# A change to a kernel

A Trainium2 kernel in raw Bass. Each change is traced through the code before it is run; then its result is given, and at the end why.

## The inputs

The reference program's inputs, by name, type and shape:

~~~text
x: float32 [3125, 128]
src: int32 [100000]
dst: int32 [100000]
edge_type_200: int32 [100000]
edge_weight1: float32 [100000, 1]
L0_gnn_V1: float32 [8, 128, 128]
L0_gnn_comp1: float32 [200, 8]
L0_gnn_loop1: float32 [128, 128]
L0_gnn_bias1: float32 [128]
L0_gnn_V2: float32 [8, 128, 128]
L0_gnn_comp2: float32 [200, 8]
L0_gnn_loop2: float32 [128, 128]
L0_gnn_bias2: float32 [128]
L1_gnn_W1: float32 [128, 128]
L1_gnn_b1: float32 [128]
L1_gnn_W2: float32 [128, 128]
L1_gnn_b2: float32 [128]
~~~

## The kernel

This version passes the check below. Parts that the changes do not touch are left out, as marked.

~~~python
from contextlib import ExitStack
import concourse.bass as bass
import numpy as np
from concourse import mybir
ALU = mybir.AluOpType
ACT = mybir.ActivationFunctionType
AX = mybir.AxisListType
F32, F16, BF16, I32, U8 = mybir.dt.float32, mybir.dt.float16, mybir.dt.bfloat16, mybir.dt.int32, mybir.dt.uint8
P = 128
N, D, E, R, NB = 3125, 128, 100000, 200, 8
GROUPS = -(-N // P)
LAST_ROWS = N - (GROUPS - 1) * P
TILES = 784
# ... lines 14 to 16 left out
QUAD = 4
# ... lines 18 to 30 left out
CHUNK = 8
# ... lines 32 to 34 left out
CPG = 4
NODES = P // CPG
SRC_BLOCKS = GROUPS
TW = 7
MAX_AT = NODES - 1
# ... lines 40 to 42 left out
KEYS = SRC_BLOCKS * TW
HALF = CHUNK // 2
HALVES = CHUNKS * 2
HALF_MAX_AT = 13
# ... lines 47 to 49 left out
WORDS, AT_BITS, EDGE_AT, HALF_BITS, HALF_EDGE_AT = 4, 5, 20, 4, 16
# ... lines 51 to 56 left out
COEF_RING = 8
ET = 8
ET_CHUNKS = TILES // ET
RH = R // 2
# ... lines 61 to 63 left out
def after(eng, sem, value):
    if isinstance(value, int) and value <= 0:
        return
    eng.wait_ge(sem, value)
# ... lines 68 to 71 left out
class Chain:
    def __init__(self, eng, sem, base=0):
        self.eng, self.sem, self.at, self.count = eng, sem, base, 0
    def link(self, ins):
        self.at, self.count = self.at + 1, self.count + 1
        ins.then_inc(self.sem, 1)
        self.eng.wait_ge(self.sem, self.at)
def semaphore(nc, t, ctx, name):
    if t.second_branch and t.numbers:
        return ctx.enter_context(nc.semaphore(name, num=t.numbers.pop()))
    made = ctx.enter_context(nc.semaphore(name))
    if t.first_branch:
        t.numbers.append(made.num)
    return made
def flat(ap):
    return ap.rearrange("p a b -> p (a b)")
# ... lines 88 to 91 left out
def prepare(nc, io, t):
    x, src, dst, norm = io["x"], io["src"], io["dst"], io["edge_weight1"]
    with ExitStack() as ctx:
        sb = lambda n, s, d: ctx.enter_context(nc.sbuf_tensor("pre_" + n, s, d))
        sem = lambda n: ctx.enter_context(nc.semaphore("pre_" + n))
# ... lines 97 to 112 left out
        comp = sb("comp", [RH, 2, 2 * NB], F32)
        rest = sb("rest", [RH, 2, 2 * NB], F32)
        raw_type, type_byte = sb("raw_type", [TYPE_ROWS, TYPE_COLS], I32), sb("type_byte", [TYPE_ROWS, TYPE_COLS], U8)
        ps = lambda n: ctx.enter_context(nc.psum_tensor("pre_" + n, [P, 512], F32))
# ... lines 117 to 128 left out
        rows = (E - full) // P
# ... lines 130 to 167 left out
        def _(act):
# ... lines 169 to 171 left out
            def relu(c):
                act.wait_ge(scale_ready, c + 1)
                for g in range(c * XG, (c + 1) * XG):
                    ins = nc.scalar.activation(t.H[:, g, :], t.X[:, g, :], ACT.Relu, bias=shift[:, g:g + 1],
                                               scale=rstd[:, g:g + 1])
# ... lines 177 to 185 left out
            nc.scalar.activation(type_byte[:, :], raw_type[:, :], ACT.Copy).then_inc(type_ready, 1)
            for out, pair, done in ((t.dst, ps_dst, dst_t), (t.norm, ps_norm, norm_t)):
                act.wait_ge(done, 1)
                nc.scalar.activation(out[:, 0:4 * P], pair[0][:, :], ACT.Copy).then_inc(columns_kept, 1)
                nc.scalar.activation(out[:, 4 * P:TILES], pair[1][:, 0:TILES - 4 * P], ACT.Copy).then_inc(columns_kept, 1)
        @block.gpsimd
        def _(pool):
# ... lines 193 to 209 left out
            g.tensor_copy(t.ident16[:, :], t.ident[:, :]).then_inc(consts_set, 1)
# ... lines 211 to 252 left out
        def _(dve):
            v = nc.vector
            k = Chain(dve, ve)
            def finish_scale(c):
# ... lines 257 to 259 left out
                v.scalar_tensor_tensor(out=shift[:, cols], in0=mv[:, cols, 0], scalar=-1.0, in1=rstd[:, cols],
                                       op0=ALU.mult, op1=ALU.mult).then_inc(scale_ready, 1)
            for c in range(GROUPS // XG):
# ... lines 263 to 270 left out
                v.tensor_scalar(rstd[:, c * XG:(c + 1) * XG], mv[:, c * XG:(c + 1) * XG, 1], EPS, None, ALU.add).then_inc(var_ready, 1)
# ... lines 272 to 281 left out
            v.tensor_tensor(diag[0][:, :, :], t.ident[:, :].unsqueeze(1).to_broadcast(cols),
                            t_min[:, :].unsqueeze(2).to_broadcast(cols), ALU.mult).then_inc(low_ready, 1)
# ... lines 284 to 287 left out
            v.tensor_tensor(diag[1][:, :, :], t.ident[:, :].unsqueeze(1).to_broadcast(cols),
                            t_max[:, :].unsqueeze(2).to_broadcast(cols), ALU.mult).then_inc(high_ready, 1)
# ... lines 290 to 361 left out
            v.scalar_tensor_tensor(out=wrong[:, f * CHUNKS:f * CHUNKS + HALVES], in0=high_h[:, :, HALF - 1], scalar=float(1 - TW),
                                   in1=n0_h[:, :, HALF - 1], op0=ALU.add, op1=ALU.is_ge)
            v.scalar_tensor_tensor(out=flags(f + 2, HALVES - 1), in0=half_begin[:, 1:HALVES], scalar=float(-HN),
                                   in1=half_begin[:, 0:HALVES - 1], op0=ALU.add, op1=ALU.is_gt)
            v.tensor_tensor(wrong[:, (f + 4) * CHUNKS:(f + 4) * CHUNKS + CHUNKS - 1], high_c[:, 0:CHUNKS - 1, HALF - 2],
                            half_begin.rearrange("p (c h) -> p c h", h=2)[:, 0:CHUNKS - 1, 1], ALU.is_ge)
            k.link(v.tensor_single_scalar(wrong[:, (f + 5) * CHUNKS - 1:(f + 5) * CHUNKS], half_begin[:, HALVES - 1:HALVES],
                                          float(N - HN), ALU.is_lt))
# ... lines 370 to 375 stand in the diff
            k.link(v.tensor_tensor(rest[:, :, :], rest[:, :, :], t.comp[:, :, 1, :], ALU.subtract))
            k.link(v.tensor_copy(t.comp[:, :, 2, :], rest[:, :, :]))
class Coefficients:
    def __init__(self, nc, io, t, ctx, name):
        self.nc, self.io, self.t = nc, io, t
        sem = lambda n: semaphore(nc, t, ctx, f"{name}_{n}")
        self.etype = ctx.enter_context(nc.sbuf_tensor(f"{name}_types", [RH, 2, ET * P], U8))
        self.onehot = ctx.enter_context(nc.sbuf_tensor(f"{name}_onehot", [RH, 2, 2, ET * P], BF16))
        self.ps = ctx.enter_context(nc.psum_tensor(f"{name}_ps", [P, 512], F32))
        self.etype_in = [sem(f"types_in{s}") for s in range(4)]
        self.summed, self.sum_ready = ctx.enter_context(nc.sbuf_tensor(f"{name}_summed", [P, ET, 2 * NB], F32)), sem("sum_ready")
        self.onehot_ready, self.product_done, self.coef_ready = sem("onehot_ready"), sem("product_done"), sem("coef_ready")
    def load(self, eng, m, s):
        after(eng, self.onehot_ready, m - 1)
        count = ET * P if not isinstance(m, int) else min(ET * P, E - m * ET * P)
        rows = self.t.types_dram.rearrange("(a n) -> a n", a=1)
        eng.dma_start(self.etype[:, s % 2, 0:count], rows[:, bass.ds(m * ET * P, count)].to_broadcast([RH, count]))\
           .then_inc(self.etype_in[s], 16)
    def make_onehot(self, eng, m, quarter_m, s):
        after(eng, self.product_done, m - 1)
        eng.wait_ge(self.etype_in[s], (quarter_m + 1) * 16)
        for h in range(2):
            ins = self.nc.vector.tensor_scalar(self.onehot[:, s % 2, h, :], self.etype[:, s % 2, :], self.t.type_id[0:RH, h:h + 1],
                                               None, ALU.is_equal)
        ins.then_inc(self.onehot_ready, 1)
    def multiply(self, eng, m, s):
        after(eng, self.coef_ready, m)
        eng.wait_ge(self.onehot_ready, m + 1)
        for e in range(ET):
            for h in range(2):
                ins = self.nc.tensor.matmul(self.ps[:, e * 6 * NB:(e + 1) * 6 * NB], self.onehot[:, s, h, e * P:(e + 1) * P],
                                            flat(self.t.comp[:, h, :, :]), start=(h == 0), stop=(h == 1))
        ins.then_inc(self.product_done, 1)
    def scale(self, eng, m, slot=None):
        eng.wait_ge(self.product_done, m + 1)
        self.nc.vector.tensor_reduce(self.summed[:, :, :], self.ps[:, 0:ET * 6 * NB].rearrange("p (e c n) -> p e n c", c=3, n=2 * NB),
                                     AX.X, ALU.add).then_inc(self.sum_ready, 1)
        eng.wait_ge(self.sum_ready, m + 1)
        for l in range(2):
# ... lines 415 to 420 stand in the diff
    def __init__(self, nc, t, ctx, name, layer, whole=True):
        self.nc, self.t, self.layer, self.in_chunks = nc, t, layer, not whole
        sb = lambda n, s, d: ctx.enter_context(nc.sbuf_tensor(f"{name}_{n}", s, d))
        sem = lambda n: semaphore(nc, t, ctx, f"{name}_{n}")
        self.sem_passed = sem("passed")
        self.ZT = sb("ZT", [P, NB, P], F32) if whole else None
        self.h_stage, self.hT = sb("h_stage", [P, P], F32), sb("hT", [P, P], F32)
        self.ps_h = ctx.enter_context(nc.psum_tensor(f"{name}_ps_h", [P, 512], F32))
        self.ps_o = self.ps_h[:, 3 * P:4 * P] if layer == 0 and not whole else ctx.enter_context(nc.psum_tensor(f"{name}_ps_o", [P, 512], F32))
        self.ps_last = self.ps_o
        self.staged, self.turned, self.hT_ready = sem("staged"), sem("turned"), sem("hT_ready")
        self.out_done, self.h_new, self.rows_out = sem("out_done"), sem("h_new"), sem("rows_out")
        if layer == 1:
            self.xs, self.r = (sb("xs", [P, P], F32), sb("r", [P, P], F32)) if whole else (t.norm[:, P:2 * P], t.norm[:, 2 * P:3 * P])
            self.hp = sb("hp", [P, P], F32) if whole else t.norm[:, 3 * P:4 * P]
            self.hn = sb("hn", [P, P], F32) if whole else t.norm[:, 4 * P:5 * P]
            self.parts, self.hnT = sb("parts", [P, 3, P], BF16), sb("hnT", [P, P], F32)
            self.stats, self.mv, self.roots = sb("stats", [P, 6], F32), sb("mv", [P, 2], F32), sb("roots", [P, 2], F32)
            self.xs_ready, self.xs_kept, self.var_ready, self.sd_ready = sem("xs_ready"), sem("xs_kept"), sem("var_ready"), sem("sd_ready")
            self.hn_ready, self.hn_turned, self.hnT_ready = sem("hn_ready"), sem("hn_turned"), sem("hnT_ready")
            self.w1_done, self.parts_ready, self.parts_kept = sem("w1_done"), sem("parts_ready"), sem("parts_kept")
            self.chain = sem("chain")
    def bank(self, g):
        return self.ps_last if is_group(g, GROUPS - 1) else self.ps_o
    def hold(self, act, sem, value):
        if isinstance(value, int) and value <= 0:
            return
        act.wait_ge(sem, value)
        act.sem_inc(self.sem_passed, 1)
    def act_stage(self, act, g):
        self.hold(act, self.turned, g)
        self.nc.scalar.activation(self.h_stage[:, :], one(self.t.H, g), ACT.Copy).then_inc(self.staged, 1)
    def act_hT(self, act, g):
        self.hold(act, self.out_done, g)
        self.hold(act, self.turned, g + 1)
        self.nc.scalar.activation(self.hT[:, :], self.ps_h[:, 0:P], ACT.Copy).then_inc(self.hT_ready, 1)
    def pe_turn(self, pe, g):
        after(pe, self.hT_ready, g)
        pe.wait_ge(self.staged, g + 1)
        self.nc.tensor.transpose(self.ps_h[:, 0:P], self.h_stage[:, :], self.t.ident[:, :]).then_inc(self.turned, 1)
# ... lines 461 to 470 left out
    def pe_out_last(self, pe, ZT, ready, count):
        t, m, bank, g = self.t, self.nc.tensor, self.bank(GROUPS - 1), GROUPS - 1
# ... lines 473 to 475 left out
        pe.wait_ge(ready, count)
# ... lines 477 to 479 left out
    def pe_turn_new(self, pe, g):
        pe.wait_ge(self.hn_ready, g + 1)
        self.nc.tensor.transpose(self.ps_h[:, P:2 * P], self.hn[:, :], self.t.ident[:, :]).then_inc(self.hn_turned, 1)
# ... lines 483 to 490 left out
    def act_x(self, act, g):
        self.hold(act, self.xs_ready, g + 1)
        self.nc.scalar.activation(one(self.t.X, g), self.xs[:, :], ACT.Copy).then_inc(self.xs_kept, 1)
        self.hold(act, self.var_ready, g + 1)
        self.nc.scalar.activation(self.roots[:, :], self.roots[:, :], ACT.Sqrt).then_inc(self.sd_ready, 1)
    def act_hnT(self, act, g):
        self.hold(act, self.w1_done, g)
        self.hold(act, self.hn_turned, g + 1)
        self.nc.scalar.activation(self.hnT[:, :], self.ps_h[:, P:2 * P], ACT.Copy).then_inc(self.hnT_ready, 1)
    def act_parts(self, act, g, rows_dram=None):
        t, s = self.t, self.nc.scalar
        self.hold(act, self.parts_ready, g + 1)
        if rows_dram is not None:
            s.activation(one(t.HP[0], g), self.hp[:, :], ACT.Copy).then_inc(self.parts_kept, 1)
        out = t.S[0][:, bass.ds(g, 1), :, :].rearrange("p a b c -> p (a b) c")
        s.activation(out, self.parts[:, :, :], ACT.Copy).then_inc(self.parts_kept, 1)
# ... lines 507 to 509 left out
    def dve_x(self, dve, g):
# ... lines 511 to 514 left out
        v.tensor_tensor(self.xs[:, :], self.bank(g)[:, 0:P], one(t.X, g), ALU.add).then_inc(self.xs_ready, 1)
# ... lines 516 to 520 left out
        v.tensor_scalar(self.roots[:, 1:2], t.deg[:, bass.ds(g, 1)], 1.0, None, ALU.add).then_inc(self.var_ready, 1)
# ... lines 522 to 540 left out
def relational_layer(nc, io, t, layer, rows_in, rows_out):
    name = f"rel{layer}"
    with ExitStack() as ctx:
        sb = lambda n, s, d: ctx.enter_context(nc.sbuf_tensor(f"{name}_{n}", s, d))
        sem = lambda n: semaphore(nc, t, ctx, f"{name}_{n}")
        ps = lambda n: ctx.enter_context(nc.psum_tensor(f"{name}_{n}", [P, 512], F32))
# ... lines 547 to 549 left out
        fin = Finish(nc, t, ctx, name, layer, whole=False)
# ... lines 551 to 560 left out
        if layer == 0:
            M = [sb(f"M{i}", [P, CHUNK, KEYS], BF16) for i in range(2)]
            lo = [sb(f"lo{i}", [P, CHUNK, P], BF16) for i in range(2)]
            A = [sb(f"A{i}", [P, SRC_BLOCKS, ZW], F16) for i in range(2)]
            ps_a = [ps("ps_a0"), ps("ps_a1")]
# ... lines 566 to 572 stand in the diff
            early_in, row_in = [sem(f"early_in{s}") for s in range(2)], sem("root_row_in")
            early_done, early_kept = sem("early_done"), sem("early_kept")
            root_row = sb("root_row", [P, QUAD * P], F32)
            roots, roots_t = t.norm[:, 5 * P:5 * P + GROUPS], t.norm[0:GROUPS, 0:P]
            plus_ready, root_ready, roots_turned, roots_kept, roots_out = (sem(n) for n in ("plus_ready", "root_ready", "roots_turned", "roots_kept", "roots_out"))
            sources, ps_p = SOURCES, [ps("ps_p0"), t.carried[0]]
# ... lines 579 to 586 left out
        AHEAD = 6
        LEAD = 4
        def hold(eng, s, value):
            if isinstance(value, int) and value <= 0:
                return
            eng.wait_ge(s, value)
            eng.sem_inc(passed, 1)
# ... lines 594 to 606 left out
        def makes(g, j):
            return layer == 0 and not (isinstance(g, int) and g * CPG + j + AHEAD >= ET_CHUNKS)
# ... lines 609 to 628 left out
        def landings(half, s, late=False):
            if layer == 1 and late:
                return PICKED // 2 * (gathers(s) * 16) + (half - PICKED // 2) * (CHUNK * 16)
            if layer == 0 and s % 2 == 1:
                return half * (CHUNK * 16) if isinstance(half, int) and half < 3 else half * (gathers(s) * 16) + 2 * 16
            return half * (gathers(s) * 16)
        @block.gpsimd
        def _(pool):
            g_ = nc.gpsimd
            def stage(which, c):
                n = (2, 2, 4)[which] * CHUNK
                g_.tensor_copy(idx[which][:, :], t.idx[:, bass.ds(c * CHUNK, n)]).then_inc(idx_ready, 1)
# ... lines 641 to 647 stand in the diff
                c = m * SLOTS_RING + s
                hold(pool, edges_done, c - LEAD)
# ... lines 650 to 656 left out
                for i in range(gathers(s, late)):
                    if isinstance(c, int) and c * CHUNK + i >= GATHERED:
                        break
                    if i == HALF:
                        half_way(c)
                    n = start * CHUNK + i
                    g_.indirect_dma_start(ring[:, s * CHUNK + i, :], None, rows_in,
                                          bass.IndirectOffsetOnAxis(ap=idx[which][:, n:n + 1], axis=0)).then_inc(landed, 16)
# ... lines 665 to 671 stand in the diff
                    hold(pool, picked, 2 * c - 4)
                elif c >= 4:
                    hold(pool, picked if c == 4 else edges_done, 2 if c == 4 else c - 4)
            for c in range(FIRST_TILES // CHUNK if layer == 0 else 0, SLOTS_RING):
# ... lines 676 to 679 left out
                for i in range(c * CHUNK, c * CHUNK + (CHUNK if layer == 0 and c < 4 else gathers(c))):
                    if i % HALF == 0:
# ... lines 682 to 693 left out
        if layer == 0:
            @block.sync
            def _(sp):
                for m in range(AHEAD):
                    co.load(sp, m, m % 4)
                def load_sources(g, j):
                    k, s = number(g + 1, j), j // 2
                    after(sp, pick_ready, 2 * k - 2)
                    rows = io["src"].rearrange("(a n) -> a n", a=1)
                    sp.dma_start(src_row[s][:, :], rows[:, bass.ds((g * CPG + (CPG + j)) * (CHUNK * P) + (CHUNK - 1) * P, P)].to_broadcast([P, P]))\
                      .then_inc(src_in[s], 16)
                def store_slab(q, parity):
                    sp.dma_start(t.A_dram[bass.ds(q, 1), :, :].rearrange("a p (b n) -> (a p) b n", n=P),
                                 A[parity][:, :, MARGIN:MARGIN + P]).then_inc(a_out, 16)
                def group(g, parity):
                    for j in range(chunks_of(g)):
# ... lines 710 to 713 left out
                        if j == 1 and not is_group(g, 0):
                            sp.wait_ge(a_kept, (g * CPG + 1) * 2)
# ... lines 716 to 720 left out
        else:
            @block.sync
            def _(sp):
                def load_sources(k, s):
                    after(sp, pick_ready, 2 * (k - (SOURCES - 1)))
                    rows = io["src"].rearrange("(a n) -> a n", a=1)
# ... lines 727 to 762 left out
        def _(dve):
# ... lines 764 to 772 left out
            def match_nodes(c, s):
                shape = [P, CHUNK, TW]
                v.tensor_tensor(match[s], t.rel[:, bass.ds(c * CHUNK, CHUNK)].unsqueeze(2).to_broadcast(shape),
                                nodes.unsqueeze(1).to_broadcast(shape), ALU.is_equal).then_inc(match_ready, 1)
            def build_lo(c, s):
                after(dve, m_free, c)
                shape = [P, CHUNK, P]
                v.tensor_tensor(lo[s][:, :, :], lows.unsqueeze(1).to_broadcast(shape),
                                t.src_lo[:, bass.ds(c * CHUNK, CHUNK)].unsqueeze(2).to_broadcast(shape), ALU.is_equal)
            def build_keys(c, s):
                shape = [P, CHUNK, KEYS]
                v.tensor_tensor(M[s][:, :, :], keys.unsqueeze(1).to_broadcast(shape),
                                t.key[:, bass.ds(c * CHUNK, CHUNK)].unsqueeze(2).to_broadcast(shape), ALU.is_equal).then_inc(m_ready, 1)
            def weigh(c, s, slot=0):
                after(dve, edges_done, c - 1)
                if layer == 0:
                    dve.wait_ge(co.coef_ready, c + 1)
                dve.wait_ge(match_ready, c + 1)
                shape = [P, CHUNK, NB, TW]
                first = slot * CHUNK if layer == 0 else c * CHUNK
                v.tensor_tensor(C[s][:, :, :, :], match[s].unsqueeze(2).to_broadcast(shape),
                                t.coef[layer][:, bass.ds(first, CHUNK), :].unsqueeze(3).to_broadcast(shape), ALU.mult).then_inc(c_ready, 1)
# ... lines 795 to 803 left out
            def make_pick(c, s, turn, halves=(0, 1)):
                for h in halves:
# ... lines 806 to 809 left out
                    shape = [P, n, P]
                    v.tensor_tensor(pick[:, b0:b0 + n, :], src_row[s][:, :].unsqueeze(1).to_broadcast(shape),
                                    node_ids[:, b0:b0 + n].unsqueeze(2).to_broadcast(shape), ALU.is_equal).then_inc(pick_ready, 1)
# ... lines 813 to 816 left out
            def keep_early(u):
# ... lines 818 to 820 left out
                into = t.early[:, bass.ds(q * (QUAD * P), cols)]
                if not isinstance(u, int) or u < QUADS:
                    dve.wait_ge(row_in, (u + 1) * 16)
                    v.scalar_tensor_tensor(out=into, in0=root_row[:, 0:cols], scalar=t.bias_col[:, 0:1], in1=ps_early[:, 0:cols],
                                           op0=ALU.mult, op1=ALU.add).then_inc(early_kept, 1)
                else:
                    dve.wait_ge(early_kept, u - QUADS + 1 + EARLY_BIAS)
                    v.tensor_tensor(into, into, ps_early[:, 0:cols], ALU.add).then_inc(early_kept, 1)
            def sum_degrees(q, parity):
                dve.wait_ge(a_kept, (q * CPG + (CPG + 1)) * 2 if not is_group(q, GROUPS - 1) else HALVES)
                after(dve, deg_done, q)
                v.tensor_reduce(deg_sum[:, :], A[parity][:, :, MARGIN:MARGIN + P].rearrange("p b n -> p n b"), AX.X, ALU.add).then_inc(deg_summed, 1)
            def keep_deg(q):
                dve.wait_ge(deg_done, q + 1)
                v.tensor_scalar(t.deg[:, bass.ds(q, 1)], fin.ps_h[:, 2 * P:2 * P + 1], 1.0, None, ALU.mult).then_inc(deg_kept, 1)
            if layer == 1:
                dve.sem_inc(early_kept, EARLY_BIAS)
                v.tensor_scalar(roots, t.deg[:, :], 1.0, None, ALU.add).then_inc(plus_ready, 1)
# ... lines 839 to 844 left out
            def group(g, parity):
                is_first, is_last = is_group(g, 0), is_group(g, GROUPS - 1)
                for j in range(chunks_of(g) if layer == 0 or not is_last else 0):
                    c, s = g * CPG + j, j % 2
                    if makes(g, j):
                        co.make_onehot(dve, c + AHEAD, g + (j + AHEAD) // 4, (j + AHEAD) % 4)
                    if layer == 0:
                        match_nodes(c, s)
                        build_lo(c, s)
                        weigh(c, s, parity * CPG + j)
                        build_keys(c, s)
                        if is_first and j < 3:
                            split_rows(split_chains, ((0, 1), (2, 3), (4,))[j])
                        if j % 2 == 0:
                            behind = (g, 1) if j == 2 else (g - 1, 3)
                            if not (isinstance(g, int) and not first_picks(c - 1)):
                                keep_picked(number(*behind), 0, (parity * CPG + j - 1) % SLOTS_RING * CHUNK + CHUNK - 1)
# ... lines 862 to 874 left out
                    if layer == 1 and not (isinstance(c, int) and c + 1 >= PICKED):
                        keep_picked(c + 1, 1 - s, (parity * CPG + j + 1) % SLOTS_RING * CHUNK + CHUNK - 1)
                    if picks_on:
                        make_pick(c + 2, (j + 2) % SOURCES, g + (j + 2) // SOURCES, (1,))
                    if layer == 1 and not (isinstance(c, int) and c + 1 >= CHUNKS):
                        match_nodes(c + 1, 1 - s)
                        weigh(c + 1, 1 - s)
                    if layer == 0 and not (isinstance(c, int) and c + AHEAD - 1 >= ET_CHUNKS):
                        co.scale(dve, c + (AHEAD - 1), (parity * CPG + j + AHEAD - 1) % COEF_RING)
                    if layer == 0 and j == 1 and not is_first and not is_last:
                        sum_degrees(g - 1, 1 - parity)
                    if layer == 0 and j == 3 and not is_first:
                        keep_deg(g - 1)
                    if layer == 1 and j == 0 and not (isinstance(g, int) and g < 2):
                        fin.dve_parts(dve, g - 2)
                    begun = unit_of(g, j - 1) if j else (unit_of(g - 1, CPG - 1) if isinstance(g, int) else None)
                    if begun is not None:
                        keep_early(begun)
# ... lines 893 to 911 left out
        def _(pe):
# ... lines 913 to 918 left out
            def positions(words):
                w = [pe.snap(r, min_val=0, max_val=(1 << 23) - 1) for r in words]
                field = lambda k, shift, bits, top: ((w[k] // (1 << shift)) % (1 << bits)).with_bounds(min_val=0, max_val=top)
                at = [field(i // HALF, AT_BITS * (i % HALF), AT_BITS, HALF_MAX_AT if layer == 0 and i < HALF else MAX_AT) for i in range(CHUNK)]
                at += [field(h, EDGE_AT, 3, TW - 1) for h in range(2)]
                if layer == 0:
                    at += [field(2, HALF_BITS * i, HALF_BITS, HALF_MAX_AT) for i in range(HALF)] + [field(2, HALF_EDGE_AT, 3, TW - 1)]
                return at
            if layer == 0:
# ... lines 928 to 934 stand in the diff
                b0, b1 = blocks_of(u)
                q = u % QUADS if isinstance(u, int) else u
# ... lines 937 to 950 left out
            def sum_slab(c, s, at):
                keyed = lambda s, i: M[s][:, i, :].rearrange("p (a w) -> p a w", w=TW)
                half_at = (at[0:HALF], at[PE_ROW:PE_ROW + HALF])
                for h in range(2):
                    into = half_bank(ps_a[h])
# ... lines 956 to 970 left out
            def sum_edges(g, c, j, at):
                s, slot = j % 2, None
# ... lines 973 to 976 left out
                pe.wait_ge((ring_even, ring_odd)[s], landings(g * (CPG // 2) + (j // 2 + 1), j, late) - 16 * max(0, gathers(j, late) - n))
# ... lines 978 to 982 left out
            def out(q, parity):
                pe.wait_ge(zt_kept, q * CPG + (CPG + 1) if not is_group(q, GROUPS - 1) else CHUNKS)
                fin.pe_out(pe, q, ZT[parity][:, :, MARGIN:MARGIN + P])
            def degrees(q):
# ... lines 987 to 989 left out
                m_.matmul(fin.ps_h[:, 2 * P:2 * P + 1], deg_sum[:, :], t.ones[:, 0:1], start=True, stop=True).then_inc(deg_done, 1)
# ... lines 991 to 1024 left out
            def group(g, parity):
                is_first, is_last = is_group(g, 0), is_group(g, GROUPS - 1)
                for j in range(chunks_of(g) if layer == 0 or not is_last else 0):
                    c = g * CPG + j
                    if layer == 1 and is_group(g, GROUPS - 2) and j == 3:
                        for k, r in enumerate(ends):
                            load_words(r, CHUNKS - 2 + k)
                    at = positions(regs[j % 2]) if layer == 0 else None
                    if layer == 0 and j == 1 and not is_first and not is_last:
# ... lines 1034 to 1039 stand in the diff
                    nth = number(g, j // 2 * 2 + 1)
                    if picks_here:
                        if is_group(g, 1) and j == 0:
# ... lines 1043 to 1049 stand in the diff
                        load_words(regs[1 - j % 2], c + 1)
                    if layer == 1 and not (isinstance(c, int) and c + 1 >= PICKED):
                        pick_rows(c + 1, 1 - j % 2)
                    if layer == 1:
                        load_words(regs[0], c)
                        at = positions(regs[0])
                    if layer == 1 and j == 0 and not (isinstance(g, int) and g < 2):
                        fin.pe_w1(pe, g - 2)
                    s, n = sum_edges(g, c, j, at)
                    first = (parity * CPG + j) * CHUNK
                    for i in range(n):
                        if layer == 1 and i == CHUNK - 1 and not (isinstance(c, int) and c >= PICKED):
                            pe.wait_ge(row_ready, c + 1)
                        if picks_here and i == HALF:
                            pick_sixth(nth, j, 2)
                        if layer == 0 and i == CHUNK - 1 and j % 2 == 1 and not (isinstance(c, int) and not first_picks(c)):
                            pe.wait_ge(row_ready, number(g, j) + 1)
                        ins = m_.matmul(bank(ps_z[s], NB)[:, :, bass.ds(at[i], TW)], ring[:, first + i, :], C[s][:, i, :, :],
                                        start=False, stop=(i == n - 1))
                    ins.then_inc(z_done, 1)
                    if not (isinstance(c, int) and c == CHUNKS - 1):
                        next_bank(c, s)
                        m_.matmul(bank(ps_z[1 - s], NB)[:, :, 0:1], ring[:, first + CHUNK - 1, :], C[s][:, CHUNK - 1, :, bass.ds(at[CHUNK], 1)],
                                  start=False, stop=False).then_inc(edges_done, 1)
                    if layer == 1 and j == 1 and not is_first and not is_last:
                        out(g - 1, 1 - parity)
# ... lines 1076 to 1088 left out
            if layer == 1:
                q, parity = GROUPS - 1, (GROUPS - 1) % 2
# ... lines 1091 to 1128 left out
        def _(act):
# ... lines 1130 to 1139 left out
            def spread_slab(g, j, parity, at, h):
# ... lines 1141 to 1145 left out
                for into, column in places(g, j, parity, at):
                    ins = s_.activation(A[into][:, :, bass.ds(column, HN)], half_bank(ps_a[h]), ACT.Copy)
                ins.then_inc(a_kept, 1)
            def spread(g, j, parity, at, s):
                hold(act, zt_kept, g * CPG + j)
                hold(act, z_done, g * CPG + (j + 1))
                if j == CPG - 1:
                    hold(act, fin.out_done, g)
# ... lines 1154 to 1159 stand in the diff
                act.wait_ge(roots_turned, 1)
                s_.activation(roots_t, ps_early[0:GROUPS, 0:P], ACT.Copy).then_inc(roots_kept, 1)
            def finish(q, rows):
# ... lines 1163 to 1168 left out
            def group(g, parity):
                is_first, is_last = is_group(g, 0), is_group(g, GROUPS - 1)
                for j in range(chunks_of(g)):
                    c, s = g * CPG + j, j % 2
                    act.load(regs, t.copy_at[0:1, bass.ds(c, 1), :].rearrange("p a b -> p (a b)"))
# ... lines 1174 to 1182 stand in the diff
                    if layer == 1 and j == 0 and not (isinstance(g, int) and (g < 2 or is_last)):
                        fin.act_parts(act, g - 2)
                    if j == 0 and is_first:
# ... lines 1186 to 1208 left out
def dense_hidden(nc, t):
    name = "gcn0"
    with ExitStack() as ctx:
        sem = lambda n: semaphore(nc, t, ctx, f"{name}_{n}")
        ps = lambda n: ctx.enter_context(nc.psum_tensor(f"{name}_{n}", [P, 512], F32))
        wide = lambda first: flat(t.ring[:, first:first + QUAD, :])
        summed, hidden, rest = ([wide(GROUPS + QUAD * (2 * k + i)) for i in range(2)] for k in range(3))
        scale = ctx.enter_context(nc.sbuf_tensor(f"{name}_scale", [P, GROUPS], F32))
# ... lines 1217 to 1225 left out
        def _(sp):
# ... lines 1227 to 1229 left out
            for s in range(SLOTS):
                sp.dma_start(flat(t.slots[s][:, :, :]), t.A_dram[s, :, :]).then_inc(t.a_in[s], 16)
# ... lines 1232 to 1270 left out
        def _(act):
            s_ = nc.scalar
            for q in range(QUADS + 1):
# ... lines 1274 to 1277 left out
                if q:
                    act.wait_ge(hp_ready, q)
                    s_.activation(t.S[1][:, own(q - 1), 0, :], t.HP[1][:, own(q - 1), :], ACT.Copy).then_inc(first_ready, 1)
                    act.wait_ge(rest_ready, q)
                    s_.activation(t.S[1][:, own(q - 1), 1, :], by_slab(rest[(q - 1) % 2], q - 1), ACT.Copy).then_inc(second_ready, 1)
        @block.vector
        def _(dve):
            v = nc.vector
            v.tensor_tensor(scale[:, :], t.dinv[:, :], t.dinv[:, :], ALU.mult).then_inc(scale_ready, 1)
            dve.wait_ge(scale_ready, 1)
            def add(q):
# ... lines 1289 to 1295 left out
            def scaled(q):
                dve.wait_ge(w_done, q + 1)
                v.tensor_tensor(t.HP[1][:, own(q), :], by_slab(ps_o[q % 2], q),
                                scale[:, own(q)].unsqueeze(2).to_broadcast([P, quad_slabs(q), P]), ALU.mult).then_inc(hp_ready, 1)
# ... lines 1300 to 1311 left out
def dense_last(nc, t, out):
    name = "gcn1"
    with ExitStack() as ctx:
        sb = lambda n, s, d: ctx.enter_context(nc.sbuf_tensor(f"{name}_{n}", s, d))
        sem = lambda n: semaphore(nc, t, ctx, f"{name}_{n}")
# ... lines 1317 to 1331 left out
        def _(sp):
            def load(g, s, m):
                if isinstance(m, int) and m == 0:
                    return
                after(sp, agg_done, g - (SLOTS - 1))
                sp.dma_start(flat(t.slots[s][:, :, :]), t.A_dram[bass.ds(g, 1), :, :].rearrange("a p n -> (a p) n")).then_inc(t.a_in[s], 16)
# ... lines 1338 to 1364 left out
class DenseTail:
    def __init__(self, nc, t, ctx, name, last):
        self.nc, self.t, self.last = nc, t, last
        sem = lambda n: semaphore(nc, t, ctx, f"{name}_{n}")
        self.z_ready, self.passed = sem("z_ready"), sem("waits_passed")
        self.layer = 1 if last else 0
        if not last:
            sb = lambda n, s, d: ctx.enter_context(nc.sbuf_tensor(f"{name}_{n}", s, d))
            ps = lambda n: ctx.enter_context(nc.psum_tensor(f"{name}_{n}", [P, 512], F32))
            self.zT, self.hp, self.r = sb("zT", [P, P], F32), sb("hp", [P, P], F32), sb("r", [P, P], F32)
            self.parts = [sb(f"parts{s}", [P, 3, P], BF16) for s in range(SLOTS)]
            self.ps_t, self.ps_o = ps("ps_t"), ps("ps_o")
            self.turned, self.zT_ready, self.w_done = sem("turned"), sem("zT_ready"), sem("w_done")
            self.parts_ready, self.parts_kept, self.chain = sem("parts_ready"), sem("parts_kept"), sem("split_chain")
            self.hp_kept = sem("hp_kept")
# ... lines 1380 to 1385 left out
        ins = self.scale_add(v, g, z, t.bias_all[self.layer][:, :])
# ... lines 1387 to 1397 left out
    def hold(self, act, sem, value):
        if isinstance(value, int) and value <= 0:
            return
        act.wait_ge(sem, value)
        act.sem_inc(self.passed, 1)
    def store(self, act, g, z, out, done):
        rows = LAST_ROWS if isinstance(g, int) and g == GROUPS - 1 else P
# ... lines 1405 to 1407 left out
        hold = lambda sem, value: self.hold(act, sem, value)
# ... lines 1409 to 1442 left out
def any_order_coefficients(nc, io, t):
    with ExitStack() as ctx:
        co = Coefficients(nc, io, t, ctx, "any_coef")
# ... lines 1446 to 1466 left out
class AnyOrder:
    def __init__(self, nc, t, ctx, name, rows_in):
        self.nc, self.t, self.rows_in, self.name = nc, t, rows_in, name
        sb = lambda n, s, d: ctx.enter_context(nc.sbuf_tensor(f"{name}_{n}", s, d))
        sem = lambda n: semaphore(nc, t, ctx, f"{name}_{n}")
        self.idx, self.rows = sb("idx", [P, 1], I32), sb("rows", [P, D], F32)
        self.match = sb("match", [P, P], F32)
        self.idx_ready, self.landed, self.done, self.passed = sem("idx_ready"), sem("landed"), sem("done"), sem("pool_waits_passed")
        self.match_ready, self.factor_ready, self.sum_ready = sem("match_ready"), sem("factor_ready"), sem("sum_ready")
        self.cleared, self.dve_passed = sem("cleared"), sem("dve_waits_passed")
# ... lines 1477 to 1493 left out
    def one_hot(self, dve, g, tile, n):
        dve.wait_ge(self.done, n + 1)
        self.nc.vector.tensor_scalar(self.match[:, :], self.t.iota128[:, :], self.t.group_lo[:, bass.ds(g, 1)],
                                     self.t.dst[:, bass.ds(tile, 1)], ALU.add, ALU.is_equal).then_inc(self.match_ready, 1)
        dve.wait_ge(self.match_ready, n + 1)
def any_order_relational(nc, t, layer, rows_in, rows_out):
    name = f"any_rel{layer}"
    with ExitStack() as ctx:
        ps = lambda n: ctx.enter_context(nc.psum_tensor(f"{name}_{n}", [P, 512], F32))
        C = ctx.enter_context(nc.sbuf_tensor(f"{name}_C", [P, NB, P], F32))
        fin = Finish(nc, t, ctx, name, layer)
# ... lines 1505 to 1513 left out
        def _(pe):
            m_ = nc.tensor
            pe.sem_inc(way.done, 1)
            with pe.Fori(0, GROUPS) as g:
                pe.wait_ge(fin.staged, g + 1)
                m_.transpose(fin.ps_h[:, 0:P], fin.h_stage[:, :], t.ident[:, :]).then_inc(fin.turned, 1)
# ... lines 1520 to 1535 left out
        def _(act):
            with act.Fori(0, GROUPS) as g:
                nc.scalar.activation(fin.h_stage[:, :], one(t.H, g), ACT.Copy).then_inc(fin.staged, 1)
                fin.hold(act, fin.turned, g + 1)
                nc.scalar.activation(fin.hT[:, :], fin.ps_h[:, 0:P], ACT.Copy).then_inc(fin.hT_ready, 1)
# ... lines 1541 to 1548 left out
        def _(dve):
# ... lines 1550 to 1553 left out
            with dve.Fori(0, GROUPS) as g:
# ... lines 1555 to 1557 left out
                with dve.Fori(0, TILES) as tile:
                    n = g * TILES + tile
                    way.one_hot(dve, g, tile, n)
                    shape = [P, NB, P]
                    v.tensor_tensor(C[:, :, :], way.match[:, :].unsqueeze(1).to_broadcast(shape),
                                    t.coef[layer][:, bass.ds(tile, 1), :].rearrange("p a b -> p (a b)").unsqueeze(2).to_broadcast(shape),
                                    ALU.mult).then_inc(way.factor_ready, 1)
# ... lines 1565 to 1578 left out
def any_order_gcn(nc, t, layer, rows_in, rows_out, out):
    name = f"any_gcn{layer}"
    last = layer == 1
    with ExitStack() as ctx:
# ... lines 1583 to 1586 left out
        chain, stored = semaphore(nc, t, ctx, f"{name}_chain"), semaphore(nc, t, ctx, f"{name}_stored")
# ... lines 1588 to 1596 left out
        def _(pe):
            pe.sem_inc(way.done, 1)
            def group(g):
                with pe.Fori(0, TILES) as tile:
# ... lines 1601 to 1603 left out
                    nc.tensor.matmul(ps_g[:, 0:P], way.match[:, :], way.rows[:, :], start=True, stop=True).then_inc(way.done, 1)
                if not last:
                    pe.wait_ge(tail.z_ready, g + 1)
                    nc.tensor.transpose(tail.ps_t[:, 0:P], z[:, :], t.ident[:, :]).then_inc(tail.turned, 1)
# ... lines 1608 to 1611 left out
        def _(act):
            def group(g):
                if last:
                    tail.store(act, g, z, out, stored)
                else:
# ... lines 1617 to 1619 left out
                    nc.scalar.activation(one(t.HP[1], g), tail.hp[:, :], ACT.Copy).then_inc(tail.parts_kept, 1)
# ... lines 1621 to 1625 left out
        def _(dve):
            v = nc.vector
            def group(g):
# ... lines 1629 to 1631 left out
                with dve.Fori(0, TILES) as tile:
# ... lines 1633 to 1635 left out
                    v.tensor_tensor(z[:, :], z[:, :], ps_g[:, 0:P], ALU.add).then_inc(way.sum_ready, 1)
# ... lines 1637 to 1648 left out
def program(nc, io, out, force_slow=False):
    t = Tensors()
    t.numbers, t.first_branch, t.second_branch = [], False, False
    with ExitStack() as ctx:
        sb = lambda n, s, d: ctx.enter_context(nc.sbuf_tensor(n, s, d))
        dram = lambda n, s, d: nc.dram_tensor(n, s, d, kind="Internal").ap()
        t.h1_dram, t.h2_dram = dram("h1_rows", (GROUPS * P, D), F32), dram("h2_rows", (GROUPS * P, D), F32)
        t.types_dram = dram("edge_types", (E,), U8)
        t.A_dram = dram("A_slabs", (GROUPS, P, SRC_BLOCKS * P), F16)
        t.X, t.H = sb("X", [P, GROUPS, D], F32), sb("H", [P, GROUPS, D], F32)
        t.V = [sb(f"V{i}", [P, NB, D], F32) for i in range(2)]
# ... lines 1660 to 1662 left out
        t.ident, t.ones, t.ones16 = sb("ident", [P, P], F32), sb("ones", [P, P], F32), sb("ones16", [P, 2], F16)
        t.idx = sb("idx_table", [P, TILES], I32)
# ... lines 1665 to 1670 stand in the diff
        t.type_id = sb("type_id", [P, 2], F32)
        t.pe_row, t.copy_at = sb("pe_row", [1, CHUNKS, WORDS], I32), sb("copy_at", [1, CHUNKS + 2, 2], I32)
# ... lines 1673 to 1675 left out
        t.first_in = [ctx.enter_context(nc.semaphore(n)) for n in ("ring_even", "ring_odd")]
        t.ident16, t.bias_col = sb("ident16", [P, P], BF16), sb("bias_col", [P, 1], F32)
# ... lines 1678 to 1687 left out
        t.HP, t.S = [None, None], [None, None]
        t.first_branch = True
        with nc.If(slow == 0):
            with ExitStack() as parts:
                t.a_in = [semaphore(nc, t, parts, f"slab_in{s}") for s in range(SLOTS)]
                t.last_in = [semaphore(nc, t, parts, f"last_blocks_in{q}") for q in range(QUADS)]
# ... lines 1694 to 1725 left out
def kernel(**inputs):
# ... lines 1727 to 1731 left out
    arrays, io = {}, {}
    for name in _INS:
        a = _np.ascontiguousarray(inputs[name])
        arrays[f"in_{name}_dram"] = a
        io[name] = nc.dram_tensor(f"in_{name}_dram", a.shape, _mybir.dt.from_np(a.dtype), kind="ExternalInput").ap()
# ... lines 1737 to 1740 left out
~~~

## The check

Each version is built for the chip and then run in the instruction-level simulator with its race detector on. The run must end, and the outputs must be finite and agree with the reference within bounds. A version can fail by a data race, a semaphore race, a deadlock, NaN or inf, wrong values, a read of memory that it has not written, or a refusal by the build. The simulator fills memory that was never written with NaN and refuses most reads of bytes that still belong to an earlier tile.

## Change 1, to the kernel above

~~~diff
--- before.py
+++ after.py
@@ -370,6 +370,10 @@
             k.link(v.tensor_reduce(bad[:, :], wrong[:, :], AX.X, ALU.add))
             k.link(v.tensor_scalar(t.slow[:, :], bad[0:1, 0:1], 0.0, None, ALU.is_gt))
             dve.wait_ge(comp_in, 64)
+            rows48 = t.fold.shape[0]
+            unit = lambda c: t.ident16[0:rows48, c * 2 * NB:(c + 1) * 2 * NB]
+            k.link(v.tensor_tensor(t.fold[:, :], unit(0), unit(1), ALU.add))
+            v.tensor_tensor(t.fold[:, :], t.fold[:, :], unit(2), ALU.add)
             k.link(v.tensor_copy(t.comp[:, :, 0, :], comp[:, :, :]))
             k.link(v.tensor_tensor(rest[:, :, :], comp[:, :, :], t.comp[:, :, 0, :], ALU.subtract))
             k.link(v.tensor_copy(t.comp[:, :, 1, :], rest[:, :, :]))
@@ -415,6 +419,57 @@
             into = self.t.coef[l][:, bass.ds(m * ET if l or slot is None else slot * ET, ET), :]
             ins = self.nc.vector.tensor_tensor(into,
                                                self.summed[:, :, :].rearrange("p e (l b) -> p l e b", l=2)[:, l, :, :],
+                                               self.t.norm[:, bass.ds(m * ET, ET)].unsqueeze(2).to_broadcast([P, ET, NB]), ALU.mult)
+        ins.then_inc(self.coef_ready, 1)
+class TurnedProducts:
+    ROWS = 3 * 2 * NB
+    def __init__(self, nc, io, t, ctx, name, ps_coef):
+        self.nc, self.io, self.t, self.ps_coef = nc, io, t, ps_coef
+        sb = lambda n, s, d: ctx.enter_context(nc.sbuf_tensor(f"{name}_{n}", s, d))
+        sem = lambda n: semaphore(nc, t, ctx, f"{name}_{n}")
+        self.etype = sb("types", [RH, 2, ET * P], U8)
+        self.onehot = sb("onehot", [RH, 2, 2, ET * P], BF16)
+        self.turned = sb("turned", [self.ROWS, ET * P], BF16)
+        self.ps = ctx.enter_context(nc.psum_tensor(f"{name}_ps", [P, 512], F32))
+        self.etype_in = [sem(f"types_in{s}") for s in range(4)]
+        self.onehot_ready, self.half_done, self.half_kept = sem("onehot_ready"), sem("half_done"), sem("half_kept")
+        self.folded, self.coef_ready = sem("folded"), sem("coef_ready")
+    def load(self, eng, m, s):
+        after(eng, self.onehot_ready, m - 1)
+        count = ET * P if not isinstance(m, int) else min(ET * P, E - m * ET * P)
+        rows = self.t.types_dram.rearrange("(a n) -> a n", a=1)
+        eng.dma_start(self.etype[:, s % 2, 0:count], rows[:, bass.ds(m * ET * P, count)].to_broadcast([RH, count]))\
+           .then_inc(self.etype_in[s], 16)
+    def make_onehot(self, eng, m, quarter_m, s):
+        after(eng, self.half_done, 2 * (m - 1))
+        eng.wait_ge(self.etype_in[s], (quarter_m + 1) * 16)
+        for h in range(2):
+            ins = self.nc.vector.tensor_scalar(self.onehot[:, s % 2, h, :], self.etype[:, s % 2, :], self.t.type_id[0:RH, h:h + 1],
+                                               None, ALU.is_equal)
+        ins.then_inc(self.onehot_ready, 1)
+    def multiply_half(self, pe, m, s, half):
+        after(pe, self.half_kept, 2 * m + half)
+        if half == 0:
+            pe.wait_ge(self.onehot_ready, m + 1)
+        for h in range(2):
+            ins = self.nc.tensor.matmul(self.ps[0:self.ROWS, :], flat(self.t.comp[:, h, :, :]), self.onehot[:, s, h, half * 512:(half + 1) * 512],
+                                        start=(h == 0), stop=(h == 1))
+        ins.then_inc(self.half_done, 1)
+    def keep_half(self, act, m, half):
+        act.wait_ge(self.half_done, 2 * m + (half + 1))
+        self.nc.scalar.activation(self.turned[:, half * 512:(half + 1) * 512], self.ps[0:self.ROWS, :], ACT.Copy).then_inc(self.half_kept, 1)
+    def fold(self, pe, m):
+        after(pe, self.coef_ready, m)
+        pe.wait_ge(self.half_kept, 2 * m + 2)
+        for e in range(ET):
+            ins = self.nc.tensor.matmul(self.ps_coef[:, e * 2 * NB:(e + 1) * 2 * NB], self.turned[:, e * P:(e + 1) * P], self.t.fold[:, :],
+                                        start=True, stop=True)
+        ins.then_inc(self.folded, 1)
+    def scale(self, eng, m, slot):
+        eng.wait_ge(self.folded, m + 1)
+        for l in range(2):
+            into = self.t.coef[l][:, bass.ds(m * ET if l else slot * ET, ET), :]
+            ins = self.nc.vector.tensor_tensor(into, self.ps_coef.rearrange("p (e l b) -> p l e b", l=2, b=NB)[:, l, :, :],
                                                self.t.norm[:, bass.ds(m * ET, ET)].unsqueeze(2).to_broadcast([P, ET, NB]), ALU.mult)
         ins.then_inc(self.coef_ready, 1)
 class Finish:
@@ -566,7 +621,7 @@
             m_ready, m_free, a_done, a_kept = sem("m_ready"), sem("m_free"), sem("a_done"), sem("a_kept")
             deg_done, deg_kept, a_out = sem("deg_done"), sem("deg_kept"), sem("a_out")
             deg_sum, deg_summed = sb("deg_sum", [P, P], F32), sem("deg_summed")
-            co = Coefficients(nc, io, t, ctx, name)
+            co = TurnedProducts(nc, io, t, ctx, name, fin.ps_h[:, P:2 * P])
             sources, ps_p = 2, [ps("ps_p")]
         else:
             ps_early = t.carried[1]
@@ -641,7 +696,7 @@
             def half_way(c):
                 at = c - LEAD
                 if layer == 0:
-                    hold(pool, co.product_done, at + (AHEAD + 1) if not (isinstance(c, int) and at + (AHEAD + 1) > ET_CHUNKS) else ET_CHUNKS)
+                    hold(pool, co.half_done, 2 * (at + (AHEAD + 1)) if not (isinstance(c, int) and at + (AHEAD + 1) > ET_CHUNKS) else 2 * ET_CHUNKS)
                 else:
                     hold(pool, picked, 2 * at + 4 if not (isinstance(c, int) and at + 2 > PICKED) else 2 * PICKED)
             def chunk(m, s, is_end=False, late=False):
@@ -665,7 +720,7 @@
             def ahead_of(c, h):
                 if layer == 0:
                     begun = {(5, 0): 1, (5, 1): 3, (6, 0): 5, (6, 1): 6, (7, 0): 7, (7, 1): 8}
-                    hold(pool, co.product_done, begun.get((c, h), 0))
+                    hold(pool, co.half_done, 2 * begun.get((c, h), 0))
                 elif c == 3:
                     hold(pool, split_done, 4 + h)
                 elif c >= 4 and h == 1:
@@ -928,7 +983,10 @@
                 load_words(regs[0], 0)
             if layer == 0:
                 for m in range(AHEAD):
-                    co.multiply(pe, m, m % 2)
+                    if m:
+                        co.fold(pe, m - 1)
+                    for half in range(2):
+                        co.multiply_half(pe, m, m % 2, half)
             def clear(b, cols):
                 return m_.matmul(b[:, 0:cols], t.zero16[:, 0:P], t.zero16[:, 0:cols], start=True, stop=False)
             def early(u, s):
@@ -1034,6 +1092,10 @@
                         out(g - 1, 1 - parity)
                     if layer == 0 and j == 2 and not is_first:
                         degrees(g - 1)
+                    if layer == 0 and not (isinstance(c, int) and c + AHEAD - 1 >= ET_CHUNKS):
+                        co.fold(pe, c + (AHEAD - 1))
+                    if makes(g, j):
+                        co.multiply_half(pe, c + AHEAD, j % 2, 0)
                     if layer == 0:
                         sum_slab(c, j % 2, at)
                     picks_here = layer == 0 and not (isinstance(g, int) and not first_picks(c if j % 2 else c + 1))
@@ -1043,7 +1105,7 @@
                             pe.wait_ge(split_done, GROUPS // SPLIT_GROUPS)
                         pick_sixth(nth, j, 0)
                     if makes(g, j):
-                        co.multiply(pe, c + AHEAD, j % 2)
+                        co.multiply_half(pe, c + AHEAD, j % 2, 1)
                     if picks_here:
                         pick_sixth(nth, j, 1)
                     if layer == 0 and not (isinstance(c, int) and c == CHUNKS - 1):
@@ -1154,6 +1216,9 @@
                 for into, column in places(g, j, parity, at):
                     ins = s_.activation(ZT[into][:, :, bass.ds(column, CN)], bank(ps_z[s], NB), ACT.Copy)
                 ins.then_inc(zt_kept, 1)
+            for m in range(AHEAD if layer == 0 else 0):
+                for half in range(2):
+                    co.keep_half(act, m, half)
             if layer == 1:
                 act.wait_ge(plus_ready, 1)
                 s_.activation(roots, roots, ACT.Sqrt).then_inc(root_ready, 1)
@@ -1174,9 +1239,13 @@
                     if layer == 0:
                         act.load(half_regs, t.half_copy_at[0:1, bass.ds(c, 1), :].rearrange("p a b -> p (a b)"))
                     at = [act.snap(r, min_val=0, max_val=MARGIN + P) for r in regs + half_regs]
+                    if makes(g, j):
+                        co.keep_half(act, c + AHEAD, 0)
                     if layer == 0:
                         spread_slab(g, j, parity, at[2:4], 0)
                         spread_slab(g, j, parity, at[4:6], 1)
+                    if makes(g, j):
+                        co.keep_half(act, c + AHEAD, 1)
                     if layer == 1 and j == 0 and not (isinstance(g, int) and g < 2):
                         fin.act_hnT(act, g - 2)
                     spread(g, j, parity, at, s)
@@ -1665,6 +1734,7 @@
         t.dst, t.norm = sb("dst_table", [P, TILES], F32), sb("norm_table", [P, TILES], F32)
         t.rel = sb("rel_table", [P, TILES], F32)
         t.comp = sb("comp_parts", [RH, 2, 3, 2 * NB], BF16)
+        t.fold = sb("fold", [TurnedProducts.ROWS, 2 * NB], BF16)
         t.group_lo = sb("group_lo", [P, GROUPS], F32)
         t.iota, t.iota128, t.zero16 = sb("iota", [P, KEYS], F32), sb("iota128", [P, P], F16), sb("zero16", [P, 512], BF16)
         t.node_id = sb("node_id", [P, SRC_BLOCKS], F32)
~~~

### Trace

1. Hunks in order.
- `prepare`, DVE: two `tensor_tensor` adds build `t.fold` from column slices of `t.ident16`.
- New class `TurnedProducts`: SBUF `etype`, `onehot`, `turned` [48, 1024] bf16; one PSUM bank `ps`; borrowed `ps_coef`; semaphores `etype_in`, `onehot_ready`, `half_done`, `half_kept`, `folded`, `coef_ready`.
- Layer 0: `co` becomes `TurnedProducts` with `ps_coef = fin.ps_h[:, P:2 * P]`.
- Pool `half_way` and `ahead_of`: waits move to `half_done` with doubled values.
- PE prologue: `fold(m - 1)` and two `multiply_half`.
- PE loop: `fold(c + 5)`, half 0 before `sum_slab`, half 1 in the old place.
- ACT prologue and loop: `keep_half` for both halves.
- `program`: `t.fold` [48, 16] bf16.

2. Values and operands. `comp` splits into three bf16 parts. `flat(t.comp[:, h, :, :])` is [100, 48] stationary and the moving slice is [100, 512], so the output is [48, 512] fp32, one bank. Each column of the one-hot selects one type, so each output is a single bf16 part and the copy into bf16 `turned` is exact. `fold[r, n]` is 1 where r mod 16 = n, and `turned[:, e*128:(e+1)*128]` times `fold` sums the three parts into 16 columns. Eight such outputs fill 128 columns, matching `p (e l b)` with l=2, b=8. All operands start at partition 0, and `scale` has one PSUM input. The arithmetic holds.

3. PSUM and semaphores. `Coefficients.ps` is replaced by `TurnedProducts.ps`, so the bank count is unchanged. Semaphores go from 8 to 9. SBUF gains 2048 + 32 bytes and loses the 512 of `summed`; the total cannot be formed from the printed lines.

4. Is `ident16` written before the fold build reads it? Pool writes it with `.then_inc(consts_set, 1)`. No printed DVE line waits on `consts_set`. DVE reads `t.ident` for `diag`, so some wait exists, but whether its value covers `ident16` is in lines left out. The second add has no link, but the following `k.link(...)` waits on a later DVE instruction, and the Trainium skill page "PSUM — Partial Sum Buffer" gives the VectorE queue as strict FIFO. `fold` is first read on PE in a later block.

5. `ps` between PE and ACT. `multiply_half(m, half)` waits `half_kept >= 2m + half`, and `keep_half` waits `half_done >= 2m + half + 1`. For m=0 half 0 there is no wait and ACT needs 1; half 1 needs `half_kept` 1; m=1 half 0 needs 2. For m=97 half 1, PE needs 195 and ACT needs 196. The two engines alternate strictly on that bank.

6. `turned` overwrite. `keep_half(m+1, 0)` writes columns 0:512 after `half_done >= 2m+3`, which is raised by a matmul issued after `fold(m)`. The same PSUM page states that matmuls complete in program order, so `fold(m)` has read `turned` by then. The prologue folds 0..4, and the loop folds c+5 for c = 0..92, ending at 97. `make_onehot(m)` waits `2(m-1)`, meaning chunk m-2 is fully consumed, which is the same slot. The wait values cover both buffers.

7. Deadlock, trip c=0. PE `fold(5)` needs `coef_ready >= 5` and `half_kept >= 12`; the ACT prologue gives 12. The DVE prologue is left out, but the loop's first `scale` is chunk 5, so chunks 0..4 precede it. `multiply_half(6, 0)` needs `onehot_ready >= 7`, given first thing in DVE trip 0. ACT runs `keep_half(6,0)`, the two `spread_slab`, then `keep_half(6,1)`; PE runs half 0, `sum_slab`, half 1. The orders agree. DVE `scale(5)` waits `folded >= 6`, which PE raises early in trip 0. Pool's largest early wait, `half_done >= 16`, means chunk 7, produced in PE trip 1 at the old position of `multiply`. No cycle appears.

8. `ps_coef` itself. `fold(m)` waits `coef_ready >= m`, so `scale(m-1)` has finished reading, and `scale(m)` waits `folded >= m+1`. These two are ordered. In layer 0 nothing else uses columns 128:256, since `pe_turn_new` belongs to layer 1. Each fold matmul has `start=True`, which clears the bank's written-bits. `ps_o` (columns 384:512) accumulates in `pe_out`, whose body is left out; it is called as one unit at j == 1 before the fold, so no fold falls inside it.

9. Is the bank shared safely? `ps_h` is one bank holding `ps_h[:, 0:P]` (`pe_turn` writes, `act_hT` reads), the degree column 256 (`degrees` writes, `keep_deg` reads), `ps_o`, and now `ps_coef`, written by PE and read by DVE on every chunk over all 128 partitions. The PSUM page states that two engines on one bank and quadrant collide even at disjoint columns, reads against reads included.

10. Group g ≥ 1, j = 2, c = 4g+2. PE order is `degrees(g - 1)`, then `co.fold(pe, c + 5)`. `degrees` writes column 256 of `ps_h`. DVE's `co.scale(dve, c + 4)` from trip c-1 reads the same bank. The wait `coef_ready >= c+5` sits in `fold`, after `degrees`. DVE trip j = 1 runs `scale` and then `sum_degrees(g - 1)`, and `degrees` reads `deg_sum`, so it must follow `deg_summed`. That pair closes for groups other than the last.

11. j = 3. DVE runs `scale(c + 5)` and then `keep_deg(g - 1)`, which waits only `deg_done` and reads `fin.ps_h[:, 2*P:2*P+1]`. After `scale` raises `coef_ready` to c+6, PE's next `fold(c + 6)` needs only that and `half_kept`; it never waits `deg_kept`. For g=1, c=7: `scale(12)` gives 13, `keep_deg(0)` follows, and `fold(13)`'s own waits do not cover it. Before reaching it, PE must finish trip 7's edge matmuls, the last of which waits `row_ready >= 2`. `keep_picked` raises that count in DVE trip 8, after `keep_deg(0)`, so the wait orders the DVE read against the PE write to that bank.

12. j = 1. `out(g - 1)` writes `ps_o` at the start of PE trip c, while `scale(c + 4)` from DVE trip c-1 may still be reading the bank. `out` waits `zt_kept >= q*4+5`, an ACT count that chains back to PE trip c-1 and to DVE work before that `scale`. Again the `coef_ready` wait comes only afterwards, in `fold`. For g=1, c=5, `scale(9)` and `pe_out(0)` are unordered. Likewise `act_hT` waits `out_done` and `turned` only, while the next trip's `fold` writes the bank with no wait on ACT.

13. Weighing. Values, shapes and byte-level ordering hold, and no deadlock was found. The fault is in `ps_h`: the new per-chunk PE writes and DVE reads share one bank with `pe_out` and `act_hT`, with no printed wait between them, from group 1 onward. The bytes are disjoint, so it registers as a bank conflict if the detector tracks banks; existing users of the bank may have been ordered by left-out lines that know nothing of `fold` or `scale`. The `ident16` read is a second, earlier possible race. The forecast is a data race, with a pass the main alternative.

Verdict before the run: it fails with a data race (chance of passing: 40 in 100).

### Result

The version failed with a data race.

~~~text
PsumBankConflict: PSUM bank conflict (core 0): PE WRITE(rel0_ps_h) and the earlier DVE READ(rel0_ps_h) both use PSUM bank 1, partitions 0-31, and nothing orders them: the earlier instruction is DVE instruction #208 and engine PE is only synchronized with DVE instructions through #205.
Prior Instruction I-1470 : DVE TensorTensor out=[dt.float32@coef1_set+512:[[6272, 128], [1, 64]]] in=[dt.float32@rel0_ps_h_set+136:[[512, 128], [16, 8], [1, 8]], dt.float32@norm_table_set+64:[[784, 128], [1, 8], [0, 8]]] op=AluOpType.mult  update:S[rel0_coef_ready]++1
Current Instruction I-3146 :  PE Matmult wait:S[rel0_staged]>=1 out=[dt.float32@rel0_ps_h_set:[[512, 128], [1, 128]]] in=[dt.float32@ident_set:[[128, 128], [1, 128]], dt.float32@rel0_h_stage_set:[[128, 128], [1, 128]]] start_tensor_calc=True stop_tensor_calc=True is_transpose=True tile_size=(128, 128) tile_position=(0, 0)  update:S[rel0_turned]++1
~~~

## Trying a fix

Step 9 found it. The PE write is the `pe_turn` transpose, waiting only for `rel0_staged`; DVE #208 is a `scale` read of `rel0_ps_h` from column 136. PE knows DVE through #205. `ps_coef` needs another bank: `co.ps`, already passed in turns between PE and ACT.

~~~diff
--- before.py
+++ after.py
@@ -424,6 +424,6 @@
 class TurnedProducts:
     ROWS = 3 * 2 * NB
-    def __init__(self, nc, io, t, ctx, name, ps_coef):
-        self.nc, self.io, self.t, self.ps_coef = nc, io, t, ps_coef
+    def __init__(self, nc, io, t, ctx, name):
+        self.nc, self.io, self.t = nc, io, t
         sb = lambda n, s, d: ctx.enter_context(nc.sbuf_tensor(f"{name}_{n}", s, d))
         sem = lambda n: semaphore(nc, t, ctx, f"{name}_{n}")
@@ -432,4 +432,5 @@
         self.turned = sb("turned", [self.ROWS, ET * P], BF16)
         self.ps = ctx.enter_context(nc.psum_tensor(f"{name}_ps", [P, 512], F32))
+        self.ps_coef = self.ps[:, 0:P]
         self.etype_in = [sem(f"types_in{s}") for s in range(4)]
         self.onehot_ready, self.half_done, self.half_kept = sem("onehot_ready"), sem("half_done"), sem("half_kept")
@@ -451,4 +452,5 @@
         after(pe, self.half_kept, 2 * m + half)
         if half == 0:
+            after(pe, self.coef_ready, m)
             pe.wait_ge(self.onehot_ready, m + 1)
         for h in range(2):
@@ -622,5 +624,5 @@
             deg_done, deg_kept, a_out = sem("deg_done"), sem("deg_kept"), sem("a_out")
             deg_sum, deg_summed = sb("deg_sum", [P, P], F32), sem("deg_summed")
-            co = TurnedProducts(nc, io, t, ctx, name, fin.ps_h[:, P:2 * P])
+            co = TurnedProducts(nc, io, t, ctx, name)
             sources, ps_p = 2, [ps("ps_p")]
         else:
@@ -1095,6 +1097,4 @@
                     if layer == 0 and not (isinstance(c, int) and c + AHEAD - 1 >= ET_CHUNKS):
                         co.fold(pe, c + (AHEAD - 1))
-                    if makes(g, j):
-                        co.multiply_half(pe, c + AHEAD, j % 2, 0)
                     if layer == 0:
                         sum_slab(c, j % 2, at)
@@ -1106,5 +1106,6 @@
                         pick_sixth(nth, j, 0)
                     if makes(g, j):
-                        co.multiply_half(pe, c + AHEAD, j % 2, 1)
+                        for half in range(2):
+                            co.multiply_half(pe, c + AHEAD, j % 2, half)
                     if picks_here:
                         pick_sixth(nth, j, 1)
@@ -1240,11 +1241,10 @@
                         act.load(half_regs, t.half_copy_at[0:1, bass.ds(c, 1), :].rearrange("p a b -> p (a b)"))
                     at = [act.snap(r, min_val=0, max_val=MARGIN + P) for r in regs + half_regs]
-                    if makes(g, j):
-                        co.keep_half(act, c + AHEAD, 0)
                     if layer == 0:
                         spread_slab(g, j, parity, at[2:4], 0)
                         spread_slab(g, j, parity, at[4:6], 1)
                     if makes(g, j):
-                        co.keep_half(act, c + AHEAD, 1)
+                        for half in range(2):
+                            co.keep_half(act, c + AHEAD, half)
                     if layer == 1 and j == 0 and not (isinstance(g, int) and g < 2):
                         fin.act_hnT(act, g - 2)
~~~

In `co.ps` the order is half 0, copy, half 1, copy, `fold`, `scale`, and the new `coef_ready >= m` wait closes the turn. The old `multiply` had that wait at the same place, so both halves move there, and both copies follow `spread_slab`. No memory is added. The remaining risk is a deadlock: PE now waits in mid-trip for ACT's slab copies, whose waits are left out. They likely need only `sum_slab` and earlier trips. Chance of passing: 77 in 100.

The patched version passed the check.

The run confirms the bank move and the new order on `co.ps`; the patched version was not run on a chip. The patch cures the fault. It gives up issuing half 0 before `sum_slab`; that move was not tested alone. Its `coef_ready` wait makes the one in `fold` redundant. "Both halves move there" is false: half 1 already stood there. What the slab copies wait for was a guess at left-out lines.

## Why change 1 failed

The Trainium skill page "PSUM — Partial Sum Buffer" rules that two engines on one bank and quadrant collide even at disjoint columns, with status 1004 and wrong reads, so a chip is harmed whenever the two overlap (not run).

In the original kernel `pe_turn` was safe from `scale`, which read its own `Coefficients.ps`.

The trace in hindsight. The forecast was right. Step 9 decided it, with the right bank and rule and `pe_turn` listed, but no step tested `pe_turn` against `scale`, the reported pair.

Step 13 is false in "from group 1 onward": the read is `scale(8)` with l = 1, in DVE trip c = 3 of group 0. The transpose comes before `fold(9)` of trip c = 4, whose `coef_ready >= 9` would have ordered it.

Step 12 is false in "with no wait on ACT": `fold(c + 5)` waits for `half_kept`, an ACT count. ACT raises that count in the trip before, so the wait does not cover the read in `act_hT`, which comes later in that trip.

Steps 4, 7, 8, 10 and 12 rested partly on left-out lines. The pairs of steps 11 and 12 were not reported; the patched version lacks them, since `fold` and `scale` left `ps_h`. The message settles that the detector tracks banks. The `ident16` read raised no race in the simulator: the failing run got past `prepare`, and the patched version, which leaves that read as it was, passed.

To carry over. When a change borrows spare columns of a PSUM tensor already in use, list every access to that bank in the same 32-partition quadrants and find the wait, or the chain of waits, between each new access and each old one on another engine, starting with the earliest trip. Disjoint columns do not count as ordering.
